# A change to a kernel

A Trainium2 kernel in raw Bass. Each change is traced through the code before it is run; then its result is given, and at the end why.

## The inputs

From the reference program:

~~~python
kernel_name = 'mk_gnn_ffn_d2_gnn_r32_2df3e9'
~~~

The reference program's inputs, by name, type and shape:

~~~text
x: float32 [3125, 256]
src: int32 [53125]
dst: int32 [53125]
edge_weight1: float32 [53125, 1]
L0_gnn_Wq: float32 [256, 256]
L0_gnn_Wk: float32 [256, 256]
L0_gnn_Wv: float32 [256, 256]
L0_gnn_Wp: float32 [256, 256]
L0_gnn_bp: float32 [256]
L0_gnn_ln1_g: float32 [256]
L0_gnn_ln1_b: float32 [256]
L0_gnn_ln2_g: float32 [256]
L0_gnn_ln2_b: float32 [256]
L0_gnn_W1: float32 [256, 1024]
L0_gnn_b1: float32 [1024]
L0_gnn_W2: float32 [1024, 256]
L0_gnn_b2: float32 [256]
L0_ffn_router_w: float32 [8, 256]
L0_ffn_w1: float32 [8, 256, 256]
L0_ffn_b1: float32 [8, 256]
L0_ffn_w2: float32 [8, 256, 256]
L0_ffn_b2: float32 [8, 256]
L1_gnn_W0: float32 [256, 256]
L1_gnn_b0: float32 [256]
L1_gnn_g0: float32 [256]
L1_gnn_beta0: float32 [256]
L1_gnn_W1: float32 [256, 256]
L1_gnn_b1: float32 [256]
L1_gnn_g1: float32 [256]
L1_gnn_beta1: float32 [256]
L1_ffn_Wr: float32 [256, 8]
L1_ffn_br: float32 [8]
L1_ffn_ln_g: float32 [8, 256]
L1_ffn_ln_b: float32 [8, 256]
L1_ffn_W1: float32 [8, 256, 1024]
L1_ffn_b1: float32 [8, 1024]
L1_ffn_W2: float32 [8, 1024, 256]
L1_ffn_b2: float32 [8, 256]
~~~

## The kernel

This version passes the check below. Parts that the changes do not touch are left out, as marked.

~~~python
import math
import numpy as np
import concourse.bass as bass
from concourse import mybir
from contextlib import ExitStack
F32 = mybir.dt.float32
F16 = mybir.dt.float16
I32 = mybir.dt.int32
U16 = mybir.dt.uint16
ALU = mybir.AluOpType
ACT = mybir.ActivationFunctionType
AX = mybir.AxisListType
ALL_MAX = bass.bass_isa.ReduceOp.max
P = 128
# ... lines 15 to 17 left out
NT = -(-N // P)
E = 53125
ET = -(-E // P)
ETP = ET + 4
# ... lines 22 to 24 left out
HEADS, HD = 8, 32
FFN = 1024
EPS = 1e-5
NEXP, TOPK = 8, 2
# ... lines 29 to 38 left out
QW = HEADS * (HD + 1)
KVW = QW + D
TCH = 4
WD = 32
NW = NT * P // WD
NQ = P // WD
QS = 832
HS = 2 * QS
CHUNK = 6
# ... lines 48 to 57 left out
C_TILER = C_TILE1 + ETP
C_WCOL = C_TILER + ETP
# ... lines 60 to 65 left out
def constants():
# ... lines 67 to 78 left out
    c[:, C_TILE1:C_TILE1 + ETP] = np.arange(ETP) + 1
    c[:, C_TILER:C_TILER + ETP] = ETP - np.arange(ETP)
# ... lines 81 to 87 left out
class Chain:
    def __init__(self, eng, sem):
        self.eng, self.sem, self.n = eng, sem, 0
    def __call__(self, ins):
        ins.then_inc(self.sem, 1)
        self.n += 1
        self.eng.wait_ge(self.sem, self.n)
def over_tiles(eng, step, count=NT):
# ... lines 96 to 128 left out
        if runs and runs[-1][1] == n:
            runs[-1][1] = n + 1
        else:
            runs.append([n, n + 1])
    with nc.Block() as block:
        @block.gpsimd
        def _(pool):
            for lo, hi in runs:
                pool.sem_clear(range(lo, hi))
SOFTWARE = (["amax_kv_in"] + [f"kv_in{r}" for r in range(GTURN)] +
            [f"scattered{layer}_{g}" for layer in range(2) for g in range(NGRP)] + [f"y_in{n}" for n in range(NT)])
def at(i, n=1):
    return bass.ds(i, n)
def column(ap, n):
    return ap[:, at(n)]
def finish_ln(k, tag):
    nc, ST = k["nc"], k["ST"]
    with ExitStack() as s:
        tmp = s.enter_context(nc.sbuf_tensor("ln_tmp" + tag, [P, 5, NT + 1], F32))
        msum, diff, m2, sq, std = (tmp[:, j, :] for j in range(5))
        var = k["VAR"][:]
        step = s.enter_context(nc.semaphore("ln_step" + tag))
        var_ready = s.enter_context(nc.semaphore("ln_var_ready" + tag))
        std_ready = s.enter_context(nc.semaphore("ln_std_ready" + tag))
        block = s.enter_context(nc.Block())
        @block.vector
        def _(dve):
            link = Chain(dve, step)
            dve.tensor_tensor(msum, ST[:, :, 1], ST[:, :, 4], ALU.add).then_inc(step, 1)
            dve.tensor_tensor(diff, ST[:, :, 1], ST[:, :, 4], ALU.subtract).then_inc(step, 1)
            link.n = 2
            link(dve.tensor_tensor(m2, ST[:, :, 2], ST[:, :, 5], ALU.add))
            link(dve.tensor_tensor(sq, diff, diff, ALU.mult))
            link(dve.tensor_scalar(m2, m2, 1.0 / D, None, ALU.mult))
            dve.scalar_tensor_tensor(out=var, in0=sq, scalar=0.25, in1=m2, op0=ALU.mult,
                                     op1=ALU.add).then_inc(var_ready, 1)
            dve.wait_ge(std_ready, 1)
            link(dve.reciprocal(k["RSTD"][:], std))
            link(dve.scalar_tensor_tensor(out=k["NMR"][:], in0=msum, scalar=-0.5, in1=k["RSTD"][:],
                                          op0=ALU.mult, op1=ALU.mult))
        @block.scalar
        def _(act):
            act.wait_ge(var_ready, 1)
            act.activation(std, var, ACT.Sqrt, bias=k["EPSC"][:, 0:1]).then_inc(std_ready, 1)
def load_and_group(k):
    nc, a, C, ST = k["nc"], k["a"], k["C"], k["ST"]
    TC = ETP // TCH
    ident, ones = C[:, C_IDENT:C_IDENT + P], C[:, C_ONES:C_ONES + P]
    with ExitStack() as s:
        def sb(name, shape, dt=F32):
            return s.enter_context(nc.sbuf_tensor(name, shape, dt))
        def sem(name):
            return s.enter_context(nc.semaphore(name))
        dsti = sb("dst_int", [P, ETP], I32)
        nfirst, nspan, ncnt = sb("nar_first", [NW, 1]), sb("nar_span", [NW, 1], I32), sb("nar_cnt", [NW, 1])
        nspanf = sb("nar_span_f", [NW, 1])
        nrows = sb("nar_rhs", [NW, 2, NW])
        ntab, ninc, nzero = sb("nar_table", [1, 2, NW]), sb("nar_inc", [1, 2, NW // 2]), sb("nar_zero", [1, NW])
        nfrom, nto = sb("nar_from", [NW, 1]), sb("nar_to", [NW, 1])
        wlo, whi = sb("win_lo", [TC, TCH]), sb("win_hi", [TC, TCH])
        dlo, dhi = sb("diag_lo", [TC, TCH, TC]), sb("diag_hi", [TC, TCH, TC])
        ge, both = sb("win_ge", [NW, ETP]), sb("win_both", [NW, ETP])
        last1, firstr = sb("last_plus1", [NW, 1]), sb("first_rev", [NW, 1])
        span, cnt = sb("win_span", [NT, 1]), sb("win_cnt", [NT, 1])
        spani, cnti = sb("win_span_i", [NT, 1], I32), sb("win_cnt_i", [NT, 1], I32)
        both2 = sb("win_rhs", [NT, 2, NT])
        ws = sb("win_start_cnt", [P, 2, NT])
        zero = sb("win_zero", [P, NT])
        cinc, base = sb("win_cinc", [P, NT]), sb("win_base", [P, NT])
        big = sb("grp_big", [P, GK, NT])
        wv, tv = sb("grp_w", [P, GK]), sb("grp_t", [P, GK])
        table = sb("grp_table", [P, GK], I32)
        pairf, pairi = sb("pair_f", [1, 1]), sb("pair_i", [1, 1], I32)
        pD = s.enter_context(nc.psum_tensor("p_dst", [TC, TCH, P], F32))
        pLo = s.enter_context(nc.psum_tensor("p_lo", [NW, 4 * P], F32))
        pHi = s.enter_context(nc.psum_tensor("p_hi", [NW, 4 * P], F32))
        pW = s.enter_context(nc.psum_tensor("p_w", [P, 4 * P], F32))
        pN = s.enter_context(nc.psum_tensor("p_nar", [P, 4 * P], F32))
        const_in, edge_in, x_in = sem("const_in"), sem("edge_in"), sem("x_in")
        dst_ready, dst_turned, diag_ready = sem("dst_ready"), sem("dst_turned"), sem("diag_ready")
# ... lines 209 to 222 stand in the diff
                         table[:]).then_inc(table_out, 16)
            sp.wait_ge(table_out, 16)
# ... lines 225 to 237 stand in the diff
            dve.memset(zero[:], 0.0)
            dve.memset(nzero[:], 0.0)
# ... lines 240 to 245 stand in the diff
            dve.wait_ge(const_in, 16)
            idents = ident[0:TC, 0:TC].unsqueeze(1).to_broadcast([TC, TCH, TC])
            dve.tensor_tensor(dlo[:], idents, wlo[:].unsqueeze(2).to_broadcast([TC, TCH, TC]),
                              ALU.mult).then_inc(diag_ready, 1)
            dve.tensor_tensor(dhi[:], idents, whi[:].unsqueeze(2).to_broadcast([TC, TCH, TC]),
                              ALU.mult).then_inc(diag_ready, 1)
            dve.wait_ge(bounds_ready, 1)
            wfirst, wnext = both2[:, 0, 0:1], both2[:, 0, 1:2]
            link(dve.tensor_scalar(wfirst, C[0:NT, C_WCOL:C_WCOL + 1], float(P), None, ALU.mult))
            link(dve.tensor_scalar(wnext, wfirst, float(P), None, ALU.add))
            def touched(count, lo, hi):
                over, inside = ge[0:count, :], both[0:count, :]
                link(dve.tensor_scalar(over, pLo[0:count, 0:ETP], hi, None, ALU.is_lt))
                link(dve.scalar_tensor_tensor(out=inside, in0=pHi[0:count, 0:ETP], scalar=lo, in1=over,
                                              op0=ALU.is_ge, op1=ALU.mult))
                link(dve.tensor_tensor(over, inside, C[0:count, C_TILE1:C_TILE1 + ETP], ALU.mult))
                link(dve.tensor_reduce(last1[0:count, :], over, AX.X, ALU.max))
                link(dve.tensor_tensor(over, inside, C[0:count, C_TILER:C_TILER + ETP], ALU.mult))
                link(dve.tensor_reduce(firstr[0:count, :], over, AX.X, ALU.max))
            link(dve.tensor_scalar(nfrom[:], C[0:NW, C_WCOL:C_WCOL + 1], float(WD), None, ALU.mult))
            link(dve.tensor_scalar(nto[:], nfrom[:], float(WD), None, ALU.add))
            touched(NW, nfrom[:], nto[:])
            link(dve.tensor_scalar(nfirst[:], firstr[:], -1.0, float(ETP), ALU.mult, ALU.add))
            link(dve.tensor_scalar(nfirst[:], nfirst[:], float(ET), None, ALU.min))
            link(dve.tensor_tensor(nspanf[:], last1[:], firstr[:], ALU.add))
            link(dve.tensor_scalar(nspanf[:], nspanf[:], float(CHUNK - 1 - ETP), float(CHUNK), ALU.add, ALU.max))
            link(dve.tensor_scalar(nspan[:], nspanf[:], float(-(-(1 << 16) // CHUNK)), None, ALU.mult))
            link(dve.tensor_scalar(nspan[:], nspan[:], 16, None, ALU.arith_shift_right))
            link(dve.tensor_copy(ncnt[:], nspan[:]))
            dve.tensor_scalar(nrows[:, 0, :], ident[0:NW, 0:NW], nfirst[:, 0:1], None, ALU.mult).then_inc(nar_ready, 1)
            dve.tensor_scalar(nrows[:, 1, :], ident[0:NW, 0:NW], ncnt[:, 0:1], None, ALU.mult).then_inc(nar_ready, 1)
            touched(NT, wfirst, wnext)
            link(dve.scalar_tensor_tensor(out=span[:], in0=last1[0:NT, :], scalar=float(GT - 1 - ETP),
                                          in1=firstr[0:NT, :], op0=ALU.add, op1=ALU.add))
            link(dve.tensor_scalar(spani[:], span[:], 0.0, None, ALU.max))
            link(dve.tensor_scalar(cnti[:], spani[:], GT.bit_length() - 1, None, ALU.arith_shift_right))
            link(dve.tensor_copy(cnt[:], cnti[:]))
            link(dve.tensor_scalar(span[:], firstr[0:NT, :], -1.0, float(ETP), ALU.mult, ALU.add))
            link(dve.tensor_scalar(both2[:, 0, :], ident[0:NT, 0:NT], span[:, 0:1], None, ALU.mult))
            dve.tensor_scalar(both2[:, 1, :], ident[0:NT, 0:NT], cnt[:, 0:1], None,
                              ALU.mult).then_inc(rhs_ready, 1)
            dve.wait_ge(starts_ready, 1)
            link(dve.tensor_copy(ws[:].rearrange("p a w -> p (a w)"), pW[:, 0:2 * NT]))
            link(dve.tensor_tensor_scan(cinc[:], ws[:, 1, :], zero[:], 0.0, ALU.add, ALU.add))
            link(dve.tensor_tensor(base[:], cinc[:], ws[:, 1, :], ALU.subtract))
            link(dve.scalar_tensor_tensor(out=base[:], in0=base[:], scalar=-float(GT), in1=ws[:, 0, :],
                                          op0=ALU.mult, op1=ALU.add))
            grp = C[:, C_GRP:C_GRP + GK]
            wide = [P, GK, NT]
            link(dve.tensor_tensor(big[:], cinc[:].unsqueeze(1).to_broadcast(wide),
                                   grp.unsqueeze(2).to_broadcast(wide), ALU.is_le))
            link(dve.tensor_reduce(wv[:], big[:], AX.X, ALU.add))
            link(dve.tensor_tensor(big[:], C[:, C_GRPW:C_GRPW + GK * NT].rearrange("p (g w) -> p g w", w=NT),
                                   wv[:].unsqueeze(2).to_broadcast(wide), ALU.is_equal))
            link(dve.tensor_tensor(big[:], big[:], base[:].unsqueeze(1).to_broadcast(wide), ALU.mult))
            link(dve.tensor_reduce(tv[:], big[:], AX.X, ALU.add))
            link(dve.scalar_tensor_tensor(out=tv[:], in0=grp, scalar=float(GT), in1=tv[:],
                                          op0=ALU.mult, op1=ALU.add))
            link(dve.tensor_scalar(tv[:], tv[:], float(ET), None, ALU.min))
            link(dve.tensor_scalar(pairi[:], cinc[0:1, NT - 1:NT], float(GTURN - 1), None, ALU.add))
            link(dve.tensor_scalar(k["GTURNS"][:], pairi[:], GTURN.bit_length() - 1, None, ALU.arith_shift_right))
            dve.scalar_tensor_tensor(out=table[:], in0=wv[:], scalar=float(GPACK), in1=tv[:], op0=ALU.mult,
                                     op1=ALU.add).then_inc(table_ready, 1)
            wtab = k["WTAB"][:].rearrange("p (w c) -> p w c", c=2)
            dve.wait_ge(nar_placed, 1)
            link(dve.tensor_copy(ntab[:].rearrange("p a w -> p (a w)"), pN[0:1, 0:2 * NW]))
            for b in range(2):
                link(dve.tensor_tensor_scan(ninc[:, b, :], ntab[:, 1, b:NW:2], nzero[:, 0:NW // 2], 0.0, ALU.add,
                                            ALU.add))
            link(dve.scalar_tensor_tensor(out=wtab[:, 0:NW, 0], in0=ntab[:, 1, :], scalar=float(GPACK), in1=ntab[:, 0, :],
                                          op0=ALU.mult, op1=ALU.add))
            link(dve.tensor_copy(wtab[:, 2:NW + 2, 1].rearrange("p (i b) -> p b i", b=2), ninc[:]))
            dve.wait_ge(x_in, 16)
            with dve.Fori(0, NT) as n:
                dve.bn_stats(ST[:, at(n), :], k["X"][:, at(n), :])
        @block.tensor
        def _(pe):
            pe.wait_ge(const_in, 16)
            pe.wait_ge(dst_ready, 1)
            for c in range(TCH):
                mm = pe.transpose(pD[:, c, :], k["DST"][:, c * TC:(c + 1) * TC], ident)
            mm.then_inc(dst_turned, 1)
            pe.wait_ge(diag_ready, 2)
            for out, diag in ((pLo, dlo), (pHi, dhi)):
                mm = pe.matmul(out[:, 0:ETP], ones[0:TC, 0:NW], diag[:].rearrange("p c t -> p (c t)"),
                               start=True, stop=True)
            mm.then_inc(bounds_ready, 1)
            pe.wait_ge(nar_ready, 2)
            pe.matmul(pN[:, 0:2 * NW], ones[0:NW, :], nrows[:].rearrange("p a w -> p (a w)"), start=True,
                      stop=True).then_inc(nar_placed, 1)
            pe.wait_ge(rhs_ready, 1)
            pe.matmul(pW[:, 0:2 * NT], ones[0:NT, :], both2[:].rearrange("p a w -> p (a w)"), start=True,
                      stop=True).then_inc(starts_ready, 1)
def table_values(nc, engine, table, lo, most):
    why = "the chip computed the table within these bounds"
    values = nc.values_load_multi_w_load_instructions(
        table[0:1, at(lo, len(most))], engines=[engine], min_val=0, max_val=max(most),
        skip_runtime_bounds_check_because=why)[1]
    return [nc.s_assert_within(v, 0, m, skip_runtime_bounds_check_because=why) for v, m in zip(values, most)]
def adjacency(k):
    nc, a, C = k["nc"], k["a"], k["C"]
    ENG = mybir.EngineType
    TURN = 4
    with ExitStack() as s:
        def sb(name, shape, dt=F32):
            return s.enter_context(nc.sbuf_tensor("adj_" + name, shape, dt))
# ... lines 352 to 359 stand in the diff
        pA = [s.enter_context(nc.psum_tensor(f"adj_p{b}", [P, 2, 4 * P], F32)) for b in range(2)]
        count_in, step, summed = sem("count_in"), sem("step"), sem("summed")
        countf, far = sb("count_wide", [P, QS]), [sb(f"src_distance{b}", [P, QS]) for b in range(2)]
        placed, far_ready = sem("placed"), [sem(f"far_ready{b}") for b in range(2)]
        last_made = [sem(f"last_made{b}") for b in range(2)]
        made, used = [sem(f"made{b}") for b in range(2)], [sem(f"used{b}") for b in range(2)]
        evicted, stored, zeros_out = sem("evicted"), [sem(f"stored{b}") for b in range(TURN)], sem("zeros_out")
        fills = []
        for name in ("slots_in", "slots_out"):
            slots = a[name].rearrange("(p r) d -> p r d", p=P)
            rows = slots.shape[1]
            fills += [slots[:, lo:min(lo + NT + 1, rows), :] for lo in range(0, rows, NT + 1)]
        block = s.enter_context(nc.Block())
        def over_windows(eng, step_of):
            with eng.Fori(0, NW // TURN) as i:
                for b in range(TURN):
                    step_of(TURN * i + b, b, i)
        def chunks_of(eng, kind, w):
            packed, = table_values(nc, kind, k["WTAB"], 2 * w, [GPACK * (ETP + 1) - 1])
            f = nc.s_assert_within(packed & (GPACK - 1), 0, ET, skip_runtime_bounds_check_because=WITHIN)
            m = nc.s_assert_within(packed >> (GPACK.bit_length() - 1), 1, ETP, skip_runtime_bounds_check_because=WITHIN)
            v0 = eng.value_load(k["WTAB"][0:1, at(2 * w + 1)], min_val=0, max_val=NW * ETP)
            return f, m, v0
        @block.sync
        def _(sp):
            sp.dma_start(count[:], a["counting"]).then_inc(count_in, 16)
            for part in fills:
                sp.dma_start(part, k["R"][:, 0:part.shape[1], :]).then_inc(zeros_out, 16)
            def window(w, b, i):
                sp.wait_ge(evicted, w + 3)
                sp.dma_start(a["adj"][at(w)].rearrange("o q d s -> (o q d) s"), out[b][:]).then_inc(stored[b], 16)
            over_windows(sp, window)
            for b in range(TURN):
                sp.wait_ge(stored[b], 16 * (NW // TURN) + 16)
# ... lines 394 to 417 stand in the diff
                dve.sem_inc(used[b], 1)
            wide = [P, CHUNK, P]
            low = C[:, C_IOTA:C_IOTA + P].unsqueeze(1).to_broadcast(wide)
            def window(w, b, i):
                p = b % 2
                f, m, v0 = chunks_of(dve, ENG.DVE, w)
                with dve.Fori(0, m) as j:
                    t = nc.s_assert_within(f + CHUNK * j, 0, ETP, skip_runtime_bounds_check_because=WITHIN)
                    dve.wait_ge(used[p], v0 + j + 1)
                    dve.scalar_tensor_tensor(out=ohk[p][:], in0=low, scalar=column(C, C_KBASE + w),
                                             in1=key[:, at(t, CHUNK)].unsqueeze(2).to_broadcast(wide),
                                             op0=ALU.add, op1=ALU.is_equal)
                    for c in range(CHUNK - 1):
                        ins = dve.tensor_scalar(ohs[p][:, c, :], count[:], column(smod, t + c), None, ALU.is_equal)
                        if c % 2 == 0:
                            ins.then_inc(made[p], 1)
            over_windows(dve, window)
        @block.tensor
        def _(pe):
            def window(w, b, i):
                p = b % 2
                _, m, v0 = chunks_of(pe, ENG.PE, w)
                def add_nothing(first):
                    for c in range(2):
                        mm = pe.matmul(pA[p][:, c, 4 * P - 1:4 * P], nought[:], count[:, 0:1], start=first, stop=not first)
                    return mm
                pe.wait_ge(evicted, w + 1)
                add_nothing(True)
                with pe.Fori(0, m) as j:
                    for n in range(CHUNK):
                        if n == CHUNK - 1:
                            pe.wait_ge(last_made[p], v0 + j + 1)
                        elif n < 2 or n == 3:
                            pe.wait_ge(made[p], (v0 + j) * (CHUNK // 2) + (n + 1) // 2 + 1)
                        for c in range(2):
                            mm = pe.matmul(pA[p][:, c, 0:QS // 2], ohk[p][:, n, :],
                                           ohs[p][:, n, c * (QS // 2):(c + 1) * (QS // 2)], start=False, stop=False)
                    mm.then_inc(used[p], 1)
                add_nothing(False).then_inc(summed, 1)
            pe.wait_ge(count_in, 16)
            pe.wait_ge(step, 1)
            over_windows(pe, window)
        @block.scalar
        def _(act):
            act.sem_inc(evicted, 2)
            for b in range(TURN):
                act.sem_inc(stored[b], 16)
            def last_onehot(w, b):
                p = b % 2
                f, m, v0 = chunks_of(act, ENG.Activation, w)
                with act.Fori(0, m) as j:
                    t = nc.s_assert_within(f + CHUNK * j + CHUNK - 1, 0, ETP + CHUNK - 1,
                                           skip_runtime_bounds_check_because=WITHIN)
                    act.wait_ge(used[p], v0 + j + 1)
                    act.activation(far[p][:], countf[:], ACT.Square, scale=-1.0,
                                   bias=column(smod, t)).then_inc(far_ready[p], 1)
                    act.wait_ge(far_ready[p], v0 + j + 1)
                    act.activation(ohs[p][:, CHUNK - 1, :], far[p][:], ACT.Relu, bias=C[:, C_ONES:C_ONES + 1],
                                   scale=-1.0).then_inc(last_made[p], 1)
            def evict(w, b, turn):
                act.wait_ge(stored[b], 16 * turn + 16)
                act.wait_ge(summed, w + 1)
                act.copy(out[b][:].rearrange("p (c s) -> p c s", c=2), pA[b % 2][:, :, 0:QS // 2]).then_inc(evicted, 1)
            act.wait_ge(count_in, 16)
            act.wait_ge(placed, 1)
            last_onehot(0, 0)
            with act.Fori(0, NW // TURN - 1) as i:
                for b in range(TURN):
                    last_onehot(TURN * i + b + 1, (b + 1) % TURN)
                    evict(TURN * i + b, b, i)
            for w in range(NW - TURN, NW):
                if w + 1 < NW:
                    last_onehot(w + 1, (w + 1) % TURN)
                evict(w, w % TURN, w // TURN)
def normalise(eng, k, out, rows, n):
    return eng.tensor_scalar(out, rows, column(k["RSTD"], n), column(k["NMR"], n), ALU.mult, ALU.add)
def heads(ap):
    return ap.rearrange("p (h c) -> p h c", c=HD + 1)
def qkv(k):
    nc, a, C, X, QX = k["nc"], k["a"], k["C"], k["X"], k["QX"]
    finish_ln(k, "0")
    ident = C[:, C_IDENT:C_IDENT + P]
    with ExitStack() as s:
        def sb(name, shape, dt=F32):
            return s.enter_context(nc.sbuf_tensor(name, shape, dt))
        def sem(name):
            return s.enter_context(nc.semaphore(name))
# ... lines 505 to 532 left out
        def _(dve):
# ... lines 534 to 536 left out
            def step(n, b, i, first, last):
# ... lines 538 to 545 left out
                key = heads(kv[b][:, 0:QW])[:, :, 0:HD]
                dve.tensor_tensor(sq[b][:, D:2 * D].rearrange("p (h c) -> p h c", c=HD), key, key,
# ... lines 548 to 558 left out
            link = Chain(dve, q_step)
# ... lines 560 to 574 left out
            link(dve.tensor_scalar(runs[:, 0:1], k["GTURNS"][:], float(GTURN), -1.0, ALU.mult, ALU.add))
            link(dve.memset(runs[:, 1:2], float(GT - 1)))
# ... lines 577 to 630 left out
def group_of(nc, engine, table, u):
    packed, = table_values(nc, engine, table, u, [GPACK * (NT + 1) - 1])
    why = "the chip computed the table within these bounds"
    return (nc.s_assert_within(packed & (GPACK - 1), 0, ET, skip_runtime_bounds_check_because=why),
            nc.s_assert_within(packed >> (GPACK.bit_length() - 1), 0, NT, skip_runtime_bounds_check_because=why))
def attention_edges(k):
# ... lines 637 to 640 left out
    with ExitStack() as s:
        def sb(name, shape, dt=F32):
            return s.enter_context(nc.sbuf_tensor(name, shape, dt))
        def sem(name):
            return s.enter_context(nc.semaphore(name))
        kv = [sb(f"kv_pair{r}", [P, GT, KVW]) for r in range(RING)]
        idx = [sb(f"gather_idx{r}", [P, GT], I32) for r in range(RING)]
# ... lines 648 to 674 left out
        def _(sp):
            def step(u, r, i, first):
# ... lines 677 to 680 left out
                sp.dma_start(idx[r][:], a["src"][:, at(t, GT)]).then_inc(idx_in[r], 16)
# ... lines 682 to 728 left out
        def _(act):
            def onehots(u, r, q):
                t, w = group_of(nc, ENG.Activation, k["GROUPS"], u)
                wait_if(act, oh_ready, u - 1)
                for j in range(GT):
                    ins = act.activation(dist[q][:, j, :], where[:, at(w), :].squeeze(1), ACT.Square, scale=-1.0,
                                         bias=column(k["DST"], t + j))
# ... lines 736 to 800 left out
def attention_max(k):
# ... lines 802 to 804 left out
    with ExitStack() as s:
        def sb(name, shape, dt=F32):
            return s.enter_context(nc.sbuf_tensor("amax_" + name, shape, dt))
        def sem(name):
            return s.enter_context(nc.semaphore("amax_" + name))
        idx, kv = sb("idx", [P, 1], I32), sb("kv", [P, KVW])
# ... lines 811 to 819 left out
        cand_ready, cand_turned, tile_done, step = (sem("cand_ready"), sem("cand_turned"), sem("tile_done"),
                                                    sem("step"))
# ... lines 822 to 829 left out
        def _(pool):
            def tile(v, g, j):
# ... lines 832 to 834 left out
                pool.tensor_copy(idx[:], k["SRC"][:, at(t + j)]).then_inc(idx_ready, 1)
# ... lines 836 to 841 left out
        def _(dve):
            STEPS = 7
            def tile(v, g, j):
# ... lines 845 to 848 left out
                then(dve.tensor_scalar(oh[:], iota, column(C, C_WBASE + w), column(k["DST"], t + j), ALU.add,
# ... lines 850 to 889 left out
def attention_out(k):
    nc, a, C, X, ACC, R, ST = k["nc"], k["a"], k["C"], k["X"], k["ACC"], k["R"], k["ST"]
    ident = C[:, C_IDENT:C_IDENT + P]
    with ExitStack() as s:
        def sb(name, shape, dt=F32):
            return s.enter_context(nc.sbuf_tensor(name, shape, dt))
        def sem(name):
            return s.enter_context(nc.semaphore(name))
# ... lines 898 to 913 left out
        def _(dve):
            link = Chain(dve, step_done)
# ... lines 916 to 969 left out
def ffn_blocks(k, ln2):
    nc, a, C, X, R, ST = k["nc"], k["a"], k["C"], k["X"], k["R"], k["ST"]
# ... lines 972 to 982 left out
    with ExitStack() as s:
        def sb(what, shape, dt=F32):
            return s.enter_context(nc.sbuf_tensor("ffn" + what, shape, dt))
        def sem(what):
            return s.enter_context(nc.semaphore("ffn" + what))
# ... lines 988 to 1018 left out
        def _(dve):
# ... lines 1020 to 1049 left out
            def early_variance():
# ... lines 1051 to 1054 left out
                link(dve.tensor_tensor(diff, st[:, :, 1], st[:, :, 4], ALU.subtract))
# ... lines 1056 to 1079 left out
            link = Chain(dve, small_step)
# ... lines 1081 to 1161 left out
        def sem(name):
            return stack.enter_context(nc.semaphore(tag + name))
# ... lines 1164 to 1172 left out
        X, C = self.k["X"], self.k["C"]
# ... lines 1174 to 1208 left out
def ffn(k):
    nc, X, R, ST = k["nc"], k["X"], k["R"], k["ST"]
    finish_ln(k, "1")
    with ExitStack() as s:
# ... lines 1213 to 1239 left out
        def _(dve):
            link = Chain(dve, step_done)
# ... lines 1242 to 1250 left out
def moe_route(k, layer):
# ... lines 1252 to 1255 left out
    with ExitStack() as s:
        def sb(name, shape, dt=F32):
            return s.enter_context(nc.sbuf_tensor(tag + name, shape, dt))
        def sem(name):
            return s.enter_context(nc.semaphore(tag + name))
# ... lines 1261 to 1265 left out
        before = sb("before", bytok)
        ends, adj, binc, cnt = k["ENDS"], k["ADJ"], k["BINC"], sb("cnt", [P, NEXP])
        blki, blk, nought = sb("blk_i", [P, NEXP], I32), sb("blk", [P, NEXP]), sb("zero", [P, NEXP])
        where = sb("where", [P, NT, TOPK])
        pairs = sb("pairs", [1, 1], I32)
# ... lines 1271 to 1281 left out
        def _(dve):
            def wide(v):
                return v.unsqueeze(2).to_broadcast(byexp)
            dve.memset(nought[:], 0.0)
            dve.memset(ends[:], 0.0)
            link = Chain(dve, step_done)
# ... lines 1288 to 1298 left out
            dve.tensor_tensor(lg[:], lg[:], wide(top[:]), ALU.subtract).then_inc(diff_ready, 1)
# ... lines 1300 to 1323 left out
            link(dve.tensor_tensor_scan(cum[:].rearrange("p e t -> p (e t)"), totals,
                                        nought[:, 0:1].to_broadcast([P, NEXP * NT]), 0.0, ALU.add, ALU.add))
            link(dve.tensor_copy(ends[:, 1:NEXP + 1], cum[:, :, NT - 1]))
            link(dve.tensor_tensor(cnt[:], ends[:, 1:NEXP + 1], ends[:, 0:NEXP], ALU.subtract))
            link(dve.tensor_scalar(blki[:], cnt[:], float(BT - 1), None, ALU.add))
            link(dve.tensor_scalar(blki[:], blki[:], BT.bit_length() - 1, None, ALU.arith_shift_right))
            link(dve.tensor_copy(blk[:], blki[:]))
            link(dve.tensor_tensor_scan(binc[:], blk[:], nought[:], 0.0, ALU.add, ALU.add))
            link(dve.tensor_tensor(adj[:], binc[:], blk[:], ALU.subtract))
            link(dve.scalar_tensor_tensor(out=adj[:], in0=adj[:], scalar=float(BT), in1=ends[:, 0:NEXP], op0=ALU.mult,
                                          op1=ALU.subtract))
            link(dve.tensor_tensor(before[:].rearrange("p e t -> p (e t)"), cum[:].rearrange("p e t -> p (e t)"), totals,
                                   ALU.subtract))
# ... lines 1337 to 1346 left out
            link(dve.tensor_scalar(k["EPAIRS"][:], pairs[:], 1, None, ALU.arith_shift_right))
# ... lines 1348 to 1357 left out
def second_ln(k):
    nc = k["nc"]
    with ExitStack() as s:
        std = s.enter_context(nc.sbuf_tensor("std2", [P, NT + 1], F32))
        std_ready, step = s.enter_context(nc.semaphore("std2_ready")), s.enter_context(nc.semaphore("ln2_step"))
# ... lines 1363 to 1367 left out
        def _(dve):
            link = Chain(dve, step)
# ... lines 1370 to 1373 left out
class Order:
    def __init__(self, k, stack, tag, p_keys, p_rows):
        nc = k["nc"]
        self.k, self.p_keys, self.p_rows = k, p_keys, p_rows
        def sb(name, shape, dt=F32):
            return stack.enter_context(nc.sbuf_tensor(tag + name, shape, dt))
# ... lines 1380 to 1382 left out
        self.tiles, self.group_i, self.group = sb("tiles", [P, 2]), sb("group_i", [P, 1], I32), sb("group", [P, 1])
        self.key, self.diag, self.less = sb("key", [P, 1]), sb("key_diag", [P, P]), sb("less", [P, NB])
        self.pos, self.hit, self.word = sb("pos", [P, 1]), sb("pos_onehot", [P, NB]), sb("word", [P, 1])
        self.first, self.by = sb("first_tile", [1, NB]), sb("needed_by", [1, NGRP, NB])
        self.need, self.need_i = sb("need", [1, NGRP]), sb("need_i", [1, NGRP], I32)
        self.step, self.diag_ready, self.keys_ready, self.hit_ready, self.rows_done, self.ready = (
            stack.enter_context(nc.semaphore(tag + what)) for what in
            ("step", "diag_ready", "keys_ready", "hit_ready", "rows_done", "ready"))
    def vector(self, dve):
        k, C = self.k, self.k["C"]
        link = Chain(dve, self.step)
# ... lines 1394 to 1396 left out
        link(dve.tensor_scalar(self.limit[:], pid, float(BT), float(BT), ALU.mult, ALU.add))
        link(dve.tensor_scalar(self.cut[:, 0, :], k["ADJ"][:], -1.0, self.limit[:, 0:1], ALU.mult, ALU.add))
        link(dve.scalar_tensor_tensor(out=self.cut[:, 1, :], in0=self.cut[:, 0, :], scalar=-float(BT), in1=ends,
# ... lines 1400 to 1408 left out
        link(dve.scalar_tensor_tensor(out=self.tiles[:], in0=self.expert[:, 0:1].to_broadcast([P, 2]), scalar=-float(NT),
                                      in1=self.count[:], op0=ALU.mult, op1=ALU.add))
        link(dve.tensor_scalar(self.tiles[:], self.tiles[:], 0.0, float(NT - 1), ALU.max, ALU.min))
        link(dve.tensor_scalar(self.key[:], self.tiles[:, 0:1], float(P), pid, ALU.mult, ALU.add))
        link(dve.scalar_tensor_tensor(out=self.key[:], in0=self.past[:], scalar=float(64 * P), in1=self.key[:],
                                      op0=ALU.mult, op1=ALU.add))
        dve.tensor_scalar(self.diag[:], ident, self.key[:, 0:1], None, ALU.mult).then_inc(self.diag_ready, 1)
        link(dve.scalar_tensor_tensor(out=self.tiles[:, 1:2], in0=self.past[:], scalar=float(P), in1=self.tiles[:, 1:2],
                                      op0=ALU.mult, op1=ALU.add))
        link(dve.tensor_copy(self.group_i[:], self.tiles[:, 0:1]))
        link(dve.tensor_scalar(self.group_i[:], self.group_i[:], GN.bit_length() - 1, None, ALU.arith_shift_right))
        link(dve.tensor_copy(self.group[:], self.group_i[:]))
        link(dve.tensor_scalar(self.group[:], self.group[:], 1.0, None, ALU.add))
        link(dve.scalar_tensor_tensor(out=self.word[:], in0=self.expert[:], scalar=64.0, in1=pid, op0=ALU.mult,
                                      op1=ALU.add))
        dve.wait_ge(self.keys_ready, 1)
        link(dve.tensor_scalar(self.less[:], self.p_keys[:, 0:NB], self.key[:, 0:1], None, ALU.is_lt))
# ... lines 1426 to 1438 left out
        dve.tensor_scalar(k["NEED"][:], self.need_i[:], 1, None, ALU.arith_shift_right).then_inc(self.ready, 1)
# ... lines 1440 to 1453 left out
def experts(k, layer):
    nc, a, C, X, ST = k["nc"], k["a"], k["C"], k["X"], k["ST"]
# ... lines 1456 to 1464 left out
    with ExitStack() as s:
        def sb(what, shape, dt=F32):
            return s.enter_context(nc.sbuf_tensor(tag + what, shape, dt))
        def sem(what):
            return s.enter_context(nc.semaphore(tag + what))
# ... lines 1470 to 1599 left out
        def _(dve):
# ... lines 1601 to 1642 left out
            dve.tensor_scalar(k["CSLOT"][:], k["SLOT"][:], float(NSLOT), None, ALU.is_lt).then_inc(slots_ready, 1)
# ... lines 1644 to 1720 left out
def moe(k, layer):
    nc = k["nc"]
    with ExitStack() as s:
        for name, shape, dt in (("W12", [P, NT, TOPK], F32), ("SLOT", [P, NT, TOPK], I32),
                                ("CSLOT", [P, NT, TOPK], I32), ("EPAIRS", [1, 1], I32), ("RUN", [P, NEXP, NT], F32),
                                ("ENDS", [P, NEXP + 1], F32), ("ADJ", [P, NEXP], F32), ("BINC", [P, NEXP], F32),
                                ("ORDER", [1, NB], I32), ("NEED", [1, NGRP], I32), ("WHEN", [1, NB], I32),
# ... lines 1728 to 1735 left out
def gnn_layer(k, layer):
    nc, a, C, X, R, ST = k["nc"], k["a"], k["C"], k["X"], k["R"], k["ST"]
# ... lines 1738 to 1744 left out
    with ExitStack() as outer:
        brows = outer.enter_context(nc.sbuf_tensor(tag + "brows", [P, 3, D], F32))
        with ExitStack() as s:
            def sb(name, shape, dt=F32):
                return s.enter_context(nc.sbuf_tensor(tag + name, shape, dt))
            def sem(name):
                return s.enter_context(nc.semaphore(tag + name))
# ... lines 1752 to 1754 left out
            raw = [sb(f"counts{r}", [P, 2, QS], U16) for r in range(RING)]
# ... lines 1756 to 1783 left out
            def _(sp):
                sp.dma_start(w[:], a[f"w_g{layer}"]).then_inc(w_in, 16)
                sp.dma_start(brows[:], a[f"rows_g{layer}"]).then_inc(w_in, 16)
                def load(h):
                    def step_of(g, n, r, b, last):
                        sp.wait_ge(wide_ready, g + 1)
                        for c in range(NQ):
                            sp.dma_start(raw[r][c * WD:(c + 1) * WD, :, :],
                                         a["adj"][at(NQ * n + c), 2 - 2 * h:4 - 2 * h].rearrange(
# ... lines 1793 to 1844 left out
            def _(dve):
                link = Chain(dve, step)
# ... lines 1847 to 1896 left out
                def early_variance():
# ... lines 1898 to 1900 left out
                    link(dve.tensor_tensor(diff, st[:, :, 1], st[:, :, 4], ALU.subtract))
# ... lines 1902 to 2012 left out
        with ExitStack() as s:
            def sem(name):
                return s.enter_context(nc.semaphore(tag + name))
# ... lines 2016 to 2061 left out
                    act.activation(R[:, part, :], R[:, part, :], ACT.Silu).then_inc(silu_done, 1)
                normed_chunk(chunks_[0][1])
                turned_early(0, 2)
                normed_chunk(chunks_[1][1])
                turned_early(2, 4)
                silu_chunk(*chunks_[0])
                normed_chunk(chunks_[2][1])
                turned_early(4, 8)
                silu_chunk(*chunks_[1])
                turned_early(8, EARLY)
                silu_chunk(*chunks_[2])
                if layer == 1:
                    for _, part in chunks_:
                        logits.scalar(act, part)
                    logits.finish(act)
        if layer == 1:
            finish_ln(k, "5")
SCRATCH = [("groups", (NG,), I32), ("adj", (NW, NQ, WD, QS), U16), ("kv", (NT * P, KVW), F32), ("slots_in", (NSLOT + 2 * BT, D), F32), ("slots_out", (NSLOT + 2 * BT, D), F32)]
def chunks(w):
    r, c = w.shape
    return np.ascontiguousarray(w.reshape(r // P, P, c).transpose(1, 0, 2))
def spread(row):
    return np.ascontiguousarray(np.broadcast_to(row.reshape(1, -1), (P, row.size)))
def cols(row):
    return np.ascontiguousarray(row.reshape(-1, P).T)
def expert_packs(w1, b1, g, b, w2, b2):
    out = []
    for e in range(len(w1)):
        out.append(np.concatenate([chunks(w1[e]).reshape(P, -1), chunks(w2[e]).reshape(P, -1), cols(b1[e]),
                                   cols(g[e]), cols(b[e]), spread(b2[e])], axis=1))
    return np.stack(out)
def layout(inputs):
    i = {n: np.asarray(v) for n, v in inputs.items()}
    def edges(v, fill):
        v = v.reshape(-1)
        v = np.concatenate([v, np.full(ETP * P - E, fill, v.dtype)])
        return np.ascontiguousarray(v.reshape(ETP, P).T)
    one, zero = np.ones((NEXP, D), np.float32), np.zeros((NEXP, D), np.float32)
    return {
        "consts": constants(),
        "counting": np.broadcast_to(np.arange(QS, dtype=np.float16), (P, QS)).copy(),
        "x": np.concatenate([i["x"], np.zeros((NT * P - N, D), i["x"].dtype)]),
        "src": edges(i["src"], 0), "dst": edges(i["dst"], PAD_DST), "edge_weight1": edges(i["edge_weight1"], 0),
        "w_qkv": chunks(np.concatenate([i["L0_gnn_Wq"], i["L0_gnn_Wk"], i["L0_gnn_Wv"]], axis=1)),
        "ffn": expert_packs(*(i["L0_gnn_" + n][None] for n in ("W1", "b1", "ln1_g", "ln1_b", "W2", "b2"))),
        "w_p": chunks(i["L0_gnn_Wp"]),
        "rows0": np.stack([spread(i["L0_gnn_" + n]) for n in ("bp", "ln1_g", "ln1_b", "ln2_g", "ln2_b")], 1),
        "router0": chunks(i["L0_ffn_router_w"].T), "router1": chunks(i["L1_ffn_Wr"]),
        "rbias1": spread(np.tile(i["L1_ffn_br"], NT)),
        "experts0": expert_packs(i["L0_ffn_w1"], i["L0_ffn_b1"], one, zero, i["L0_ffn_w2"], i["L0_ffn_b2"]),
        "experts1": expert_packs(i["L1_ffn_W1"], i["L1_ffn_b1"], i["L1_ffn_ln_g"], i["L1_ffn_ln_b"],
                                 i["L1_ffn_W2"], i["L1_ffn_b2"]),
        "w_g0": chunks(i["L1_gnn_W0"].T), "w_g1": chunks(i["L1_gnn_W1"].T),
        "rows_g0": np.stack([spread(i["L1_gnn_" + n]) for n in ("b0", "g0", "beta0")], 1),
        "rows_g1": np.stack([spread(i["L1_gnn_" + n]) for n in ("b1", "g1", "beta1")], 1),
    }
def program(nc, a):
    with ExitStack() as life:
        k = {"nc": nc, "a": a}
        def keep(name, shape, dt=F32, until=life):
            k[name] = until.enter_context(nc.sbuf_tensor(name + "_kept", shape, dt))
        for name in SOFTWARE:
            k[name] = life.enter_context(nc.semaphore(name))
        keep("X", [P, NT + 1, D])
        keep("C", [P, C_END])
        keep("ST", [P, NT + 1, 6])
        keep("VAR", [P, NT + 1])
        keep("RSTD", [P, NT + 1])
        keep("NMR", [P, NT + 1])
        keep("EPSC", [P, 1])
        keep("RAW", [P, NT + 1, NEXP])
        with ExitStack() as gnn:
            keep("R", [P, NT + 1, D], F32, gnn)
            keep("INVDEG", [P, NT], F32, gnn)
            with ExitStack() as att:
                keep("DST", [P, ETP], F32, att)
                keep("SRC", [P, ETP], I32, att)
                keep("BIAS", [P, ETP], F32, att)
                keep("FLAG", [P, 1], F32, att)
                keep("MAXRUNS", [1, 2], I32, att)
# ... lines 2142 to 2149 stand in the diff
                qkv(k)
                attention_max(k)
                attention_edges(k)
                attention_out(k)
            recycle_semaphores(nc)
            ffn(k)
            moe(k, 0)
            recycle_semaphores(nc)
            gnn_layer(k, 0)
            gnn_layer(k, 1)
        recycle_semaphores(nc)
        moe(k, 1)
def kernel(**inputs):
    import concourse.bacc as _bacc
    from concourse.bass_utils import run_bass_kernel_spmd as _run
    arrays = layout(inputs)
    nc = _bacc.Bacc("TRN2", target_bir_lowering=False, num_devices=1)
    a = {n: nc.dram_tensor(n, v.shape, mybir.dt.from_np(v.dtype), kind="ExternalInput").ap()
         for n, v in arrays.items()}
    for n, shape, dt in SCRATCH:
        a[n] = nc.dram_tensor(n, shape, dt, kind="Internal").ap()
    a["out"] = nc.dram_tensor("out", (N, D), F32, kind="ExternalOutput").ap()
    program(nc, a)
    r = _run(nc, [arrays], core_ids=[0])
    return r.results[0]["out"]
~~~

## The check

Each version is built for the chip and then run in the instruction-level simulator with its race detector on. The run must end, and the outputs must be finite and agree with the reference within bounds. A version can fail by a data race, a semaphore race, a deadlock, NaN or inf, wrong values, a read of memory that it has not written, or a refusal by the build. The simulator fills memory that was never written with NaN and refuses most reads of bytes that still belong to an earlier tile. The race detector takes semaphore waits and drains, with what follows from them, as order. Queue order serves between TensorE's matmuls and transposes, except in the row-tile case below; on another engine it does not order a compute instruction's write after an earlier compute instruction's read, whatever the distance. It also counts as data races, when nothing orders them, two engines on one PSUM bank and 32-partition quadrant, reads included; two matmuls from different row tiles of one tiling mode into one bank and quadrant; and two Pool instructions in which different Q7 cores both read or both write the same 16 partitions, the cores being counted from each operand's start partition. A wait on an engine's compute instruction covers its earlier compute instructions. Most reads of SBUF or PSUM bytes last written under another tensor's name are refused, padding included.

## Change 1, to the kernel above

~~~diff
--- before.py
+++ after.py
@@ -209,14 +209,17 @@
         bounds_ready, rhs_ready, starts_ready = sem("bounds_ready"), sem("rhs_ready"), sem("starts_ready")
         table_ready, table_out, table_in = sem("table_ready"), sem("table_out"), sem("table_in")
         dst_in, nar_ready, nar_placed = sem("dst_in"), sem("nar_ready"), sem("nar_placed")
-        step = sem("group_step")
+        step, src_in, key_step, high_ready = sem("group_step"), sem("src_in"), sem("key_step"), sem("high_ready")
+        srcf, quarter = sb("key_src", [P, ETP]), sb("key_quarter", [P, ETP])
+        dhigh, dlow = sb("key_dst_high", [P, ETP], I32), sb("key_dst_window", [P, ETP])
+        key, smod = k["KEY"], k["SMOD"]
         block = s.enter_context(nc.Block())
         @block.sync
         def _(sp):
             sp.dma_start(dsti[:], a["dst"]).then_inc(dst_in, 16)
             sp.dma_start(C[:], a["consts"]).then_inc(const_in, 16)
+            sp.dma_start(k["SRC"][:], a["src"]).then_inc(src_in, 16)
             sp.dma_start(k["X"][:, 0:NT, :], a["x"].rearrange("(t p) d -> p t d", p=P)).then_inc(x_in, 16)
-            sp.dma_start(k["SRC"][:], a["src"]).then_inc(edge_in, 16)
             sp.dma_start(k["BIAS"][:], a["edge_weight1"]).then_inc(edge_in, 16)
             sp.wait_ge(table_ready, 1)
             sp.dma_start(a["groups"].rearrange("(p g) -> p g", p=P),
@@ -225,13 +228,30 @@
             sp.dma_start(k["GROUPS"][0:1, :], a["groups"].rearrange("(o g) -> o g", o=1)).then_inc(table_in, 16)
             sp.wait_ge(table_in, 16)
             sp.wait_ge(x_in, 16)
-            sp.wait_ge(edge_in, 32)
+            sp.wait_ge(edge_in, 16)
         @block.gpsimd
         def _(pool):
             pool.memset(k["EPSC"][:], EPS)
             pool.memset(k["ST"][:, NT, :], 0.0)
+            pool.memset(k["X"][:, NT, :], 0.0)
+            pool.memset(key[:, ETP:ETP + CHUNK], -1.0)
+            pool.memset(smod[:, ETP:ETP + CHUNK], -1.0)
+            link = Chain(pool, key_step)
+            pool.wait_ge(high_ready, 1)
+            link(pool.tensor_copy(dlow[:], dhigh[:]))
+            link(pool.tensor_scalar(dlow[:], dlow[:], float(P - WD), None, ALU.mult))
+            link(pool.tensor_tensor(key[:, 0:ETP], dlow[:], k["DST"][:], ALU.add))
+            pool.wait_ge(src_in, 16)
+            link(pool.tensor_copy(srcf[:], k["SRC"][:]))
+            link(pool.tensor_scalar(quarter[:], srcf[:], float(QS), None, ALU.is_ge))
+            for q in range(2, NQ):
+                link(pool.tensor_scalar(dlow[:], srcf[:], float(q * QS), None, ALU.is_ge))
+                link(pool.tensor_tensor(quarter[:], quarter[:], dlow[:], ALU.add))
+            link(pool.tensor_scalar(dlow[:], quarter[:], float(QS), None, ALU.mult))
+            pool.tensor_tensor(smod[:, 0:ETP], srcf[:], dlow[:], ALU.subtract)
+            link(pool.tensor_scalar(quarter[:], quarter[:], float(WD), None, ALU.mult))
+            pool.tensor_tensor(key[:, 0:ETP], quarter[:], key[:, 0:ETP], ALU.add)
             pool.memset(k["R"][:], 0.0)
-            pool.memset(k["X"][:, NT, :], 0.0)
         @block.vector
         def _(dve):
             link = Chain(dve, step)
@@ -240,6 +260,9 @@
             dve.memset(k["WTAB"][:], 0)
             dve.wait_ge(dst_in, 16)
             dve.tensor_copy(k["DST"][:], dsti[:]).then_inc(dst_ready, 1)
+            dve.wait_ge(dst_ready, 1)
+            dve.tensor_scalar(dhigh[:], dsti[:], WD.bit_length() - 1, None,
+                              ALU.arith_shift_right).then_inc(high_ready, 1)
             dve.wait_ge(dst_turned, 1)
             link(dve.tensor_reduce(wlo[:], pD[:], AX.X, ALU.min))
             link(dve.tensor_reduce(whi[:], pD[:], AX.X, ALU.max))
@@ -352,8 +375,7 @@
         def sem(name):
             return s.enter_context(nc.semaphore("adj_" + name))
         count, nought = sb("count_src", [P, QS], F16), sb("nought", [P, P], F16)
-        srcf, quarter, smod = sb("src", [P, ETP]), sb("quarter", [P, ETP]), sb("src_in_quarter", [P, ETP + CHUNK])
-        dsti, dlow, key = sb("dst_int", [P, ETP], I32), sb("dst_window", [P, ETP]), sb("key", [P, ETP + CHUNK])
+        key, smod = k["KEY"], k["SMOD"]
         ohk = [sb(f"onehot_key{b}", [P, CHUNK, P], F16) for b in range(2)]
         ohs = [sb(f"onehot_src{b}", [P, CHUNK, QS], F16) for b in range(2)]
         out = [sb(f"counts{b}", [P, QS], U16) for b in range(TURN)]
@@ -394,24 +416,7 @@
             sp.wait_ge(zeros_out, 16 * len(fills))
         @block.vector
         def _(dve):
-            link = Chain(dve, step)
-            dve.memset(key[:, ETP:ETP + CHUNK], -1.0)
-            dve.memset(smod[:, ETP:ETP + CHUNK], -1.0)
-            dve.memset(nought[:], 0.0)
-            link(dve.tensor_copy(srcf[:], k["SRC"][:]))
-            link(dve.tensor_copy(dsti[:], k["DST"][:]))
-            link(dve.tensor_scalar(quarter[:], srcf[:], float(QS), None, ALU.is_ge))
-            for q in range(2, NQ):
-                link(dve.scalar_tensor_tensor(out=quarter[:], in0=srcf[:], scalar=float(q * QS), in1=quarter[:],
-                                              op0=ALU.is_ge, op1=ALU.add))
-            link(dve.scalar_tensor_tensor(out=smod[:, 0:ETP], in0=quarter[:], scalar=-float(QS), in1=srcf[:],
-                                          op0=ALU.mult, op1=ALU.add))
-            link(dve.tensor_scalar(dsti[:], dsti[:], WD.bit_length() - 1, None, ALU.arith_shift_right))
-            link(dve.tensor_copy(dlow[:], dsti[:]))
-            link(dve.scalar_tensor_tensor(out=key[:, 0:ETP], in0=dlow[:], scalar=float(P - WD), in1=k["DST"][:],
-                                          op0=ALU.mult, op1=ALU.add))
-            link(dve.scalar_tensor_tensor(out=key[:, 0:ETP], in0=quarter[:], scalar=float(WD), in1=key[:, 0:ETP],
-                                          op0=ALU.mult, op1=ALU.add))
+            dve.memset(nought[:], 0.0).then_inc(step, 1)
             dve.wait_ge(count_in, 16)
             dve.tensor_copy(countf[:], count[:]).then_inc(placed, 1)
             for b in range(2):
@@ -2142,8 +2147,11 @@
                 keep("GROUPS", [1, NG], I32, att)
                 keep("GTURNS", [1, 1], I32, att)
                 keep("WTAB", [1, 2 * (NW + 2)], I32, att)
-                load_and_group(k)
-                adjacency(k)
+                with ExitStack() as counts:
+                    keep("KEY", [P, ETP + CHUNK], F32, counts)
+                    keep("SMOD", [P, ETP + CHUNK], F32, counts)
+                    load_and_group(k)
+                    adjacency(k)
                 keep("ACC", [P, NT + 1, VW], F32, att)
                 keep("QX", [P, NT + 1, QW], F32, att)
                 keep("WHERE", [P, NT + 1, P], F32, att)
~~~

### Trace

1. The diff, hunk by hunk.
   - load_and_group declarations: new semaphores src_in, key_step, high_ready; new tiles srcf, quarter, dlow (F32) and dhigh (I32), all [P, ETP]; key and smod alias k["KEY"], k["SMOD"].
   - sync: the SRC load moves before X and increments src_in instead of edge_in; the last wait falls from edge_in 32 to 16.
   - gpsimd: the X pad memset moves up; pad columns of key and smod are set; a Chain on key_step computes both; the R memset comes last.
   - vector: a wait on dst_ready, then dhigh = dsti >> 5 with high_ready.
   - adjacency: local srcf, quarter, smod, dsti, dlow, key go; aliases replace them.
   - adjacency vector: the chain goes; the nought memset increments step.
   - program: KEY and SMOD [P, ETP + CHUNK] live over the two calls in a stack of their own.

2. Sizes. E = 53125 gives ET = 416, ETP = 420. Each [P, 420] tile takes 1680 bytes, so four take 6720; KEY and SMOD take 426 × 4 = 1704 each, 3408 together. In adjacency the six local tiles of the old code came to 4 × 1680 + 2 × 1704 = 10128 bytes against 3408 now, so that scope shrinks. In load_and_group the growth is 10128 bytes. Its total cannot be formed because several constants and the constant-table width are left out; the growth is small against the 208 KiB that the Trainium skill gives as usable. With the `counts` stack closed before `keep("ACC", ...)`, the later tiles have the same live set under them as before.

3. Does the DMA accounting still hold? src_in has one increment of 16, awaited by `pool.wait_ge(src_in, 16)`. edge_in now has only the BIAS load, so 16 is its full count. The Trainium skill says only the full 16 means the data has landed; both waits use it. SP no longer waits for SRC, but Pool does, before its block part ends, so the load is complete before later blocks. No two loads share either semaphore.

4. DVE's new lines. `dve.tensor_copy(k["DST"][:], dsti[:]).then_inc(dst_ready, 1)`, then `dve.wait_ge(dst_ready, 1)`, then the shift into dhigh. dsti was awaited with dst_in 16. dst_ready rises once to 1 and both PE and DVE wait for 1; nothing clears it. The shift has int32 in and out with the immediate 6 - 1 = 5, since 32.bit_length() is 6. high_ready is attached to that shift, which itself comes after the completed DST copy. A Pool wait on high_ready therefore covers dhigh and DST alike.

5. Pool chain by values. key_step goes to 1 after dlow = float(dhigh), 2 after dlow × 96, 3 after key = dlow + DST. Each link waits for its own count, so in-place dlow is safe. Then srcf (4), quarter = srcf >= 832 (5). For q = 2: dlow = srcf >= 1664 (6), quarter += dlow (7). For q = 3: threshold 2496 (8), add (9). dlow = quarter × 832 (10).
   The smod subtract carries no increment. Then quarter × 32 (11), and the final key add carries none.

6. Does an unchained instruction conflict with a neighbour? The smod subtract reads srcf and dlow and writes smod; the next instruction reads and writes quarter only, and its wait at 11 covers the subtract as an earlier Pool instruction. quarter is overwritten in place: its last other reader was the instruction that reached 10, already awaited. The final key add reads quarter (awaited at 11) and key (awaited at 3), and its output matches its input elementwise. The R memset after it touches other bytes. No hazard is left there.

7. Pool cores: the Trainium skill warns that consecutive Pool instructions are no barrier between Q7 cores when one reads partitions that another core wrote. Every operand here starts at partition 0 and spans 128, so core k keeps to 16k to 16k+15 in each instruction, and the chain waits come on top. The memsets on key[:, 420:426] and smod[:, 420:426] are disjoint from columns 0 to 419.

8. Legality on Pool. All operands are SBUF, none PSUM, which GpSimd cannot touch. int32 to fp32 copies, tensor_scalar with mult or is_ge, and two-input add and subtract in fp32 are used. The code already issues Pool `tensor_copy`; the Trainium skill names tensor_tensor and tensor_copy on GpSimd but does not state anything against tensor_scalar there. No 4-byte alignment question arises. A refusal of is_ge on this engine is the residual doubt.

9. Are the values the same? Old: key = (dst >> 5) × 96 + dst + quarter × 32, smod = src − quarter × 832. New: same terms, all integers far below 2^24. For dst = 100, src = 1700: shift 3, 288 + 100 = 388, quarter 2, key 452, smod 36; both forms agree. The shift now reads dsti directly rather than DST converted back to integer, the same integers, pad destinations included. Pad columns stay −1.

10. Removed waits in adjacency. The old chain first incremented step after the nought memset; PE waits `pe.wait_ge(step, 1)`. Now the memset itself carries that one increment, so nought is written when PE reads it. DVE's reads of key and smod and ACT's smod bias used in-block order through the chain and placed; now the writers are in the earlier Block. Is that crossing ordered? In the same way k["ST"], written by bn_stats without an increment at the end of this block, is read in finish_ln, and R's uncounted memset is read by adjacency's `fills` DMAs with no other wait. So the Block end is what orders engines, and it orders key and smod too. `link` was used nowhere else in the printed adjacency code: window uses plain then_inc on made. The used[b] increments remain.

11. Reads of KEY in window: t up to at most 420 with 6 columns reaches 425, within 426, all written under the KEY name. ACT's smod column index is at most 425. adjacency no longer reads SRC; attention_max reads it after this block.

12. Deadlock: Pool waits on high_ready, which needs only dst_in and DVE itself; src_in needs only an SP load issued before any SP wait. No engine in the block waits on Pool. Semaphore numbers: three more names; the allocator's state and recycle_semaphores are partly left out, so exhaustion cannot be counted.

13. Weighing: no race, stale read or wrong value emerged. The riskiest new access is Pool's read of DST and dhigh written by DVE, closed by `pool.wait_ge(high_ready, 1)` behind the shift that carries that increment. Remaining risk is a build refusal over a Pool operation or semaphore count. The forecast is a pass.

Verdict before the run: it passes the check (chance of passing: 85 in 100).

### Result

The version passed the check.

## Why change 1 passed

A near version deadlocked:

~~~text
DeadlockException: Deadlock detected!
simulate(): machine quiescent with 6 timeline(s) still parked — deadlock:
  The program has branches, so an instruction said to be still to come may never run.
  Core 0: PE is stuck at I-698 (RegisterMove, just before kernel.py:364): adj_step (Sem168) is 0 and must be >= 1. Nothing found on this core adds to it under that name.
  Core 0: DVE is stuck at I-12461 (FusedRegOps, just before kernel.py:432): adj_used0 (Sem177) is 1 and must be >= 2. PE I-765 (Matmult, kernel.py:458) would add 1, but comes 28 instructions after I-698, where PE is stuck; 1 more instruction would add to it.
[cut]
~~~

From that version to this one:

~~~diff
--- before.py
+++ after.py
@@ -417,5 +417,5 @@
         @block.vector
         def _(dve):
-            dve.memset(nought[:], 0.0)
+            dve.memset(nought[:], 0.0).then_inc(step, 1)
             dve.wait_ge(count_in, 16)
             dve.tensor_copy(countf[:], count[:]).then_inc(placed, 1)
~~~

The change removes the vector chain from adjacency, and that chain was also the only thing that raised `step`. In the old code `link(dve.tensor_copy(srcf[:], k["SRC"][:]))` and the links after it incremented it, and the tensor engine waited with `pe.wait_ge(step, 1)`, after `pe.wait_ge(count_in, 16)` and before its windows. With the chain gone, the wait can pass only because of `dve.memset(nought[:], 0.0).then_inc(step, 1)`.

The near version has the bare memset. Its message says that PE is stuck at I-698 with adj_step 0, needing 1, and that nothing on the core adds to it under that name. DVE is then stuck on adj_used0, 1 against 2: `dve.sem_inc(used[b], 1)` supplies the 1, and the matmul I-765, which would add another, comes 28 instructions after I-698. The rule is from the code and the message: a wait needs an increment that can still run.

The increment sits on the memset itself, so it also signals that `nought`, which `add_nothing` reads as its stationary operand, has been written. The PSUM page asks that an increment ride on the producing instruction.

The moved arithmetic holds because `pool.wait_ge(high_ready, 1)` follows both vector writes, `pool.wait_ge(src_in, 16)` covers the load, and the Pool links order its dependent steps.

On a chip. No chip run of this version is shown, and a pass in the simulator leaves that open.

The trace in hindsight. The forecast was right. Step 10 decided it: it tied `pe.wait_ge(step, 1)` to the memset's single increment. Steps 4 to 6 closed the moved arithmetic.

In the old code that step 10 describes, the first increment rode on the srcf copy, which follows the memset, and the memset had none of its own. Step 12 looked for deadlock only in load_and_group, although step 10 had covered the adjacency wait.

The result settles the doubts left in steps 8 and 12: the build accepted `is_ge` in a Pool tensor_scalar, and the semaphores sufficed. Step 2's space total rested on left-out lines, and the build accepted that too.

To carry over. When a change deletes a chain of instructions that each increment a semaphore, look for waits on other engines that used that count, and check that a remaining increment rides on the instruction whose data the waiter reads, or on a later compute instruction of the same engine, or comes on a drain of that engine or behind a wait or drain that covers that instruction.
